# A change to a kernel

A Trainium2 kernel in Tile for eight cores. Each change is traced through the code before it is run; then its result is given, and at the end why.

## The inputs

From the reference program:

~~~python
kernel_name = 'mk_rec_standalone_d1_rec_r8_6376e6'
_drawn_inputs = setup_float32
def setup_float32(seed: int=0):
    np.random.seed(seed)
    _w = jnp.asarray
    def _rec_inputs():
        import jax
        import jax.numpy as jnp
        _rk = jax.random.key(0)
        r_x = -0.00103678 + 1.00048 * jax.random.normal(jax.random.fold_in(_rk, 1), (512, 40, 16), jnp.float32)
        return r_x
    r_x = _rec_inputs()
    def _L0_rec_setup():
        import jax, jax.numpy as jnp
        import numpy as np
        B, M, D = (256, 40, 16)
        LAYERS = [128, 128, 128]
        key = jax.random.key(0)
        ks = jax.random.split(key, 8)
        s = 0.05
        x = jax.random.normal(ks[0], (B, M, D), jnp.float32)
        w0 = jax.random.normal(ks[1], (128, M * M), jnp.float32) * s
        b0 = jax.random.normal(ks[2], (128,), jnp.float32) * s
        w1 = jax.random.normal(ks[3], (128, 64 * M), jnp.float32) * s
        b1 = jax.random.normal(ks[4], (128,), jnp.float32) * s
        w2 = jax.random.normal(ks[5], (128, 64 * M), jnp.float32) * s
        b2 = jax.random.normal(ks[6], (128,), jnp.float32) * s
        wl = jax.random.normal(ks[7], (1, 64 * 3), jnp.float32) * s
        return {'x': x, 'w0': w0, 'b0': b0, 'w1': w1, 'b1': b1, 'w2': w2, 'b2': b2, 'wl': wl}
    _L0_rec_all = _L0_rec_setup()
    _L0_rec_in = {k: v for k, v in _L0_rec_all.items() if k in ('w0', 'b0', 'w1', 'b1', 'w2', 'b2', 'wl')}
    del _L0_rec_all
    return {'r_x': r_x, 'L0_rec_w0': _L0_rec_in['w0'], 'L0_rec_b0': _L0_rec_in['b0'], 'L0_rec_w1': _L0_rec_in['w1'], 'L0_rec_b1': _L0_rec_in['b1'], 'L0_rec_w2': _L0_rec_in['w2'], 'L0_rec_b2': _L0_rec_in['b2'], 'L0_rec_wl': _L0_rec_in['wl']}
def setup_float32(seed=0):
    import zlib
    import numpy as np
    out = dict(_drawn_inputs(seed))
    spreads = {}
    factors = {'L0_rec_b2': 8.0}
    for name, (base, spread) in spreads.items():
        noise = np.random.default_rng([zlib.crc32(name.encode()), seed]).standard_normal(out[name].shape)
        drawn = base * np.exp(spread * noise) if base else spread * noise
        out[name] = jnp.asarray(drawn.astype(out[name].dtype))
    for name, factor in factors.items():
        out[name] = (out[name] * factor).astype(out[name].dtype)
    return out
def setup_inputs():
    return {k: jnp.asarray(v).astype(jnp.bfloat16) for k, v in setup_float32(0).items()}
~~~

## The kernel

This version passes the check below.

~~~python
from concourse import mybir, bass
BF = mybir.dt.bfloat16
F32 = mybir.dt.float32
MUL = mybir.AluOpType.mult
ADD = mybir.AluOpType.add
EQ = mybir.AluOpType.is_equal
RELU = mybir.ActivationFunctionType.Relu
AX = mybir.AxisListType
def input_shard_spec():
    return {"r_x": (("core_a", "core_b", "hbm"), None, None),
            "L0_rec_w1": ("hbm", ("core_a", "core_b"))}
def _ap(ap, off, dims):
    return bass.AP(ap.tensor, ap.offset + off, [list(ap.ap[0])] + dims)
def kernel(tc, ins, outs):
    nc = tc.nc
    x, out = ins["r_x"], outs[0]
    w0, w1, w2 = ins["L0_rec_w0"], ins["L0_rec_w1"], ins["L0_rec_w2"]
    b0, b1, b2 = ins["L0_rec_b0"], ins["L0_rec_b1"], ins["L0_rec_b2"]
    wl = ins["L0_rec_wl"]
    M, D, H = 40, 16, 512
    xs = [nc.dram_tensor(f"xs{c}", [M, H], BF) for c in range(2)]
    with tc.sbuf_pool(name="cst", bufs=1) as cp, \
            tc.sbuf_pool(name="zp", bufs=14) as zp, \
            tc.sbuf_pool(name="tp", bufs=2) as tpool, \
            tc.tile_pool(name="ps", bufs=1, space=bass.MemoryType.PSUM) as pp, \
            tc.manual_schedule():
        xt = x.rearrange("b m d -> m b d")
        XT = [cp.tile([128, H], BF, name=f"XT{c}") for c in range(2)]
        XB = [cp.tile([128, 5, H], BF, name=f"XB{c}") for c in range(2)]
        W0n = cp.tile([128, 1600], BF, name="W0n")
        W1n = cp.tile([64, 640], BF, name="W1n")
        W1x = cp.tile([128, 320], BF, name="W1x")
        W1e = cp.tile([128, 8, 320], BF, name="W1e")
        W2n = cp.tile([128, 1280], BF, name="W2n")
        bias = cp.tile([128, 3], F32, name="bias")
        bias_b = cp.tile([128, 3], BF, name="bias_b")
        WL = cp.tile([128, 10, 4], BF, name="WL")
        act0 = cp.tile([128, 2], BF, name="act0")
        WZ = cp.tile([128, H], BF, name="WZ")
        nc.vector.memset(XT[0][:], 0.0)
        nc.vector.memset(act0[:], 0.0)
        nc.vector.memset(WZ[:], 0.0)
        nc.vector.memset(XT[1][:], 0.0)
        nc.vector.memset(WL[:], 0.0)
        def xsv(c):
            return xs[c][:, :].rearrange("m (b d) -> m b d", d=D)
        def xb_load(eng, c, t0, t1):
            h = xs[c][:, :]
            src = bass.AP(h.tensor, h.offset + t0 * H, [[0, 16], [5 * H, 8], [1, (t1 - t0) * H]])
            eng.dma_start(out=XB[c][:, t0:t1, :], in_=src)
        with nc.allow_non_contiguous_dma(reason="transposing and tiny loads"):
            def xt_load(eng, c):
                eng.dma_start(out=XT[c][0:40, :].rearrange("m (b d) -> m b d", d=D), in_=xt[:, 32 * c:32 * c + 32, :])
            xt_load(nc.scalar, 0)
            nc.scalar.activation(out=act0[:, 0:1], in_=act0[:, 1:2], func=RELU)
            nc.sync.dma_start(out=xsv(0), in_=xt[:, 0:32, :])
            nc.sync.dma_start(out=W0n[:], in_=w0[:, :])
            nc.sync.dma_start(out=xsv(1), in_=xt[:, 32:64, :])
            nc.sync.dma_start(out=bias_b[:, 0:1], in_=b0[:].unsqueeze(1))
            nc.sync.dma_start(out=bias_b[:, 1:2], in_=b1[:].unsqueeze(1))
            b2h = b2[64:128]
            nc.sync.dma_start(out=bias_b[:, 2:3], in_=bass.AP(b2h.tensor, b2h.offset, [[0, 2], [1, 64], [1, 1]]))
            nc.sync.dma_start(out=W1n[:], in_=w1[:, :])
            xb_load(nc.sync, 0, 2, 4)
            xt_load(nc.sync, 1)
            xb_load(nc.sync, 1, 0, 2)
            xb_load(nc.sync, 1, 2, 4)
            xb_load(nc.sync, 0, 4, 5)
            xb_load(nc.sync, 1, 4, 5)
            for hf in range(2):
                nc.sync.dma_start(out=W2n[64 * hf:64 * hf + 64, :], in_=w2[64:128, 1280 * hf:1280 * hf + 1280])
            wlh = wl[:, :]
            for l in range(2):
                src = bass.AP(wlh.tensor, wlh.offset + 64 * l, [[1, 64], [0, 4], [1, 1]])
                nc.sync.dma_start(out=_ap(WL[64:128], 16 * l, [[5, 4], [1, 1]]), in_=src)
            for hf in range(2):
                src = bass.AP(wlh.tensor, wlh.offset + 128, [[1, 64], [0, 2], [1, 1]])
                nc.sync.dma_start(out=_ap(WL[64 * hf:64 * hf + 64], 32 + hf, [[6, 2], [1, 1]]), in_=src)
        ones = cp.tile([128, 128], BF, name="ones")
        nc.gpsimd.memset(ones[:], 1.0)
        def sel(out_ap, in_ap, pattern, base):
            nc.gpsimd.affine_select(out=out_ap, in_=in_ap, compare_op=EQ, fill=0.0, base=base,
                                    pattern=pattern, channel_multiplier=1)
        SX = cp.tile([128, 6, 128], BF, name="SX")
        v16 = ones[:].rearrange("k (a b) -> k a b", b=8)
        v8 = ones[:, 0:64].rearrange("k (a b) -> k a b", b=8)
        vc0 = ones[:, 0:64].rearrange("k (a u b) -> k a u b", a=2, u=4)
        vc1 = ones[:, 0:64].rearrange("k (b a u) -> k b a u", a=2, u=4)
        def s16(i):
            return SX[:, i, :].rearrange("k (a b) -> k a b", b=8)
        ident = cp.tile([128, 128], BF, name="ident")
        sel(ident[:], ones[:], [[-1, 128]], 0)
        sel(s16(0), v16, [[-1, 16], [0, 8]], -4)
        sel(s16(2), v16, [[0, 16], [-5, 8]], 0)
        sel(s16(3), v16, [[0, 16], [-5, 8]], -1)
        sel(s16(1), v16, [[-1, 16], [0, 8]], -24)
        sel(SX[:, 4, 0:64].rearrange("k (a b) -> k a b", b=8), v8, [[-5, 8], [0, 8]], -4)
        sel(SX[:, 4, 64:128].rearrange("k (a u b) -> k a u b", a=2, u=4), vc0, [[-20, 2], [-1, 4], [0, 8]], 0)
        sel(SX[:, 5, 0:64].rearrange("k (a b) -> k a b", b=8), v8, [[0, 8], [-5, 8]], -4)
        sel(SX[:, 5, 64:128].rearrange("k (b a u) -> k b a u", a=2, u=4), vc1, [[0, 8], [-20, 2], [-1, 4]], 0)
        WT0 = cp.tile([128, 9, 128], BF, name="WT0")
        WT2 = cp.tile([128, 20, 64], BF, name="WT2")
        X0 = [[cp.tile([128, H], BF, name=f"X0_{c}{q}") for q in range(2)] for c in range(2)]
        E0 = [cp.tile([128, H], BF, name=f"E0_{c}") for c in range(2)]
        y = pp.tile([4, 256], F32, name="y", tag="y", bufs=1)
        yfirst = [True]
        def wtile(shape=(128, H), dt=F32):
            return pp.tile(list(shape), dt, name="w", tag="w", bufs=5)
        def selmm(c, i):
            p = wtile()
            nc.tensor.matmul(p[:], lhsT=SX[:, i, :], rhs=XT[c][:], start=True, stop=True)
            return p
        def warm(n):
            p = wtile()
            for _ in range(n):
                nc.tensor.matmul(p[:], lhsT=WZ[:, 0:128], rhs=WZ[:], start=True, stop=True)
        warm(3)
        warm(3)
        SP = cp.tile([128, 2, 128], BF, name="SP")
        for g in range(4):
            for v in ((0, 1) if g < 2 else (1,)):
                sel(SP[32 * g:32 * g + 32, v, :].rearrange("k (a b) -> k a b", b=8),
                    v16[32 * g:32 * g + 32], [[-1, 16], [0, 8]], -16 * v)
        nc.gpsimd.tensor_copy(bias[:], bias_b[:])
        for i, dst in ((0, X0[0][0][:]), (2, XB[0][:, 0, :]), (3, XB[0][:, 1, :]), (1, X0[0][1][:])):
            p = selmm(0, i)
            nc.scalar.copy(dst, p[:])
        W = W0n[:]
        WE = cp.tile([128, 128], BF, name="WE")
        nc.gpsimd.tensor_copy(WE[:, 0:64].rearrange("o (a b) -> o a b", b=8), _ap(W, 164, [[200, 8], [5, 8]]))
        for ga in range(2):
            nc.gpsimd.tensor_copy(WE[:, 64 + 32 * ga:96 + 32 * ga].rearrange("o (u g v) -> o u g v", g=2, v=4),
                                  _ap(W, 800 * ga, [[40, 4], [20, 2], [1, 4]]))
        for h0 in (4, 24):
            o = _ap(W, 40 * h0, [[40, 16], [20, 2], [1, 4]])
            nc.vector.tensor_tensor(out=o, in0=o, in1=_ap(W, h0, [[1, 16], [800, 2], [40, 4]]), op=ADD)
        for g in range(2):
            o = _ap(W, 165 + 20 * g, [[200, 8], [5, 3], [1, 4]])
            nc.vector.tensor_tensor(out=o, in0=o, in1=_ap(W, 204 + 800 * g, [[5, 8], [200, 3], [40, 4]]), op=ADD)
        def wtrans(pt, i, src):
            nc.tensor.transpose(pt[:, i, :], src, ident[:])
        L0T = [(q, t) for q in range(2) for t in range(4)]
        pa = wtile((128, 5, 128), BF)
        for k in range(5):
            q, t = L0T[k]
            wtrans(pa, k, _ap(W, 40 * (4 + 20 * q) + t, [[5, 128]]))
        nc.scalar.copy(WT0[:, 0:5, :], pa[:])
        pa = wtile((128, 4, 128), BF)
        for k in range(5, 8):
            q, t = L0T[k]
            wtrans(pa, k - 5, _ap(W, 40 * (4 + 20 * q) + t, [[5, 128]]))
        wtrans(pa, 3, WE[:])
        nc.scalar.copy(WT0[:, 5:9, :], pa[:])
        def zt(G):
            return zp.tile([128, 4, H], BF, name="z", tag="z")
        def dmul(P, c, t0, t1):
            z = zp.tile([128, 4, H], BF, name="z", tag="z")
            G = t1 - t0
            nc.vector.tensor_tensor(out=z[:, 0:G, :], in0=P[:].unsqueeze(1).broadcast_to([128, G, H]),
                                    in1=XB[c][:, t0:t1, :], op=MUL)
            return [z[:, k, :] for k in range(G)]
        def pmul(P, c, t):
            z = zp.tile([128, H], BF, name="zg", tag="zg")
            nc.gpsimd.tensor_tensor(out=z[:], in0=P[:], in1=XB[c][:, t, :], op=MUL)
            return z[:]
        def acc_tile(shape=(128, H)):
            return pp.tile(list(shape), F32, name="acc", tag="acc", bufs=2)
        def layer0_products(c, ppe1):
            res = {}
            res[(0, 0)], res[(0, 1)] = dmul(X0[c][0], c, 0, 2)
            res[(1, 0)] = pmul(X0[c][1], c, 0)
            (res[(1, 1)],) = dmul(X0[c][1], c, 1, 2)
            res[(0, 2)], res[(0, 3)] = dmul(X0[c][0], c, 2, 4)
            res[(1, 2)], res[(1, 3)] = dmul(X0[c][1], c, 2, 4)
            z = zp.tile([128, H], BF, name="ze", tag="ze")
            nc.vector.tensor_tensor(out=z[:], in0=E0[c][:], in1=ppe1[:], op=MUL)
            res["e"] = z[:]
            return res
        def layer0_mm(acc, res, keys, first, last):
            for n, k in enumerate(keys):
                i = 8 if k == "e" else L0T.index(k)
                nc.tensor.matmul(acc[:], lhsT=WT0[:, i, :], rhs=res[k], start=(first and n == 0),
                                 stop=(last and n == len(keys) - 1))
        ORD = [(0, 0), (0, 1), (1, 1), (0, 2), (0, 3), (1, 0), (1, 2), (1, 3), "e"]
        def relu(l, acc):
            T = tpool.tile([128, H], BF, name="T", tag="T", bufs=4)
            nc.scalar.activation(out=T[:], in_=acc[:], func=RELU, bias=bias[:, l:l + 1])
            return T
        def dup(l, acc):
            T = tpool.tile([128, H], BF, name="T2", tag="T2", bufs=2)
            nc.scalar.activation(out=T[64:128, :], in_=acc[0:64, :], func=RELU, bias=bias[0:64, l:l + 1])
            return T
        def replicate(T, T2=None):
            ps = [None] * 4
            for q in (0, 2, 1, 3):
                ps[q] = wtile()
                g, v = q // 2, q % 2
                S = T
                if T2 is not None and v == 1:
                    g, S = g + 2, T2
                nc.tensor.matmul(ps[q][:], lhsT=SP[32 * g:32 * g + 32, v, :], rhs=S[32 * g:32 * g + 32, :],
                                 start=True, stop=True)
            return ps
        def evac(p):
            P = tpool.tile([128, H], BF, name="P", tag="P", bufs=8)
            nc.scalar.copy(P[:], p[:])
            return P
        def wldot(lhsT, rhs, last=False):
            nc.tensor.matmul(y[:], lhsT=lhsT, rhs=rhs, start=yfirst[0], stop=last)
            yfirst[0] = False
        def direct(l, c, T):
            for hf in range(2):
                wldot(WL[64:128, 4 * l + 2 * c + hf, :], T[64:128, 256 * hf:256 * hf + 256])
        def w2_group(g):
            p = [wtile((128, 10, 64), BF) for _ in range(2)]
            for k in range(10):
                q, t = divmod(k, 5)
                for hf in range(2):
                    r = slice(64 * hf, 64 * hf + 64)
                    nc.tensor.transpose(p[hf][:, k, :], _ap(W2n[r], 640 * q + t, [[5, 128]]), ident[r, r])
            for hf in range(2):
                nc.scalar.copy(WT2[:, 10 * hf:10 * hf + 10, :], p[hf][:])
        def products(P, c, q):
            r = dmul(P[q], c, 0, 4)
            return [r, pmul(P[q], c, 4)]
        def mm1(acc, q, res, ts, st, sp):
            for n, t in enumerate(ts):
                z = res[q][1] if t == 4 else res[q][0][t]
                for hf in range(2):
                    nc.tensor.matmul(acc[64 * hf:64 * hf + 64, :], lhsT=W1e[:, 2 * q + hf, 64 * t:64 * t + 64],
                                     rhs=z, start=(st and n == 0),
                                     stop=(sp and n == len(ts) - 1), skip_group_check=True)
        def mm2(acc, q, res, ts, st, sp):
            for n, t in enumerate(ts):
                z = res[q][1] if t == 4 else res[q][0][t]
                for hf in range(2):
                    nc.tensor.matmul(acc[64 * hf:64 * hf + 64, :], lhsT=WT2[:, 5 * q + t, :],
                                     rhs=z[:, 256 * hf:256 * hf + 256], start=(st and n == 0),
                                     stop=(sp and n == len(ts) - 1), skip_group_check=True)
        DV = list(range(4))
        def ev(dst, p):
            nc.scalar.copy(dst[:], p[:])
        p = wtile((128, 5, 64), BF)
        for t in range(5):
            nc.tensor.transpose(p[:, t, :], _ap(W1n[:], t, [[5, 128]]), ident[0:64, 0:64])
        ev(E0[0], selmm(0, 4))
        nc.scalar.copy(W1x[:], p[:].rearrange("p t o -> p (t o)"))
        e1 = selmm(0, 5)
        res0 = layer0_products(0, e1)
        w1cc = tc.collective(replica_groups=[list(range(8))], shared_outs=[W1e[:]], sems=1)
        cc = w1cc.__enter__()
        (w1sem,) = cc.sems
        cc.remote_dma_broadcast_einops(W1e[:], W1x[:], remote_sem=w1sem, repeat="R p f -> S p R f")
        acc0 = acc_tile()
        layer0_mm(acc0, res0, ORD[0:3], True, False)
        ev(X0[1][0], selmm(1, 0))
        ev(X0[1][1], selmm(1, 1))
        layer0_mm(acc0, res0, ORD[3:5], False, False)
        layer0_mm(acc0, res0, ORD[5:], False, True)
        T = relu(0, acc0)
        ev(E0[1], selmm(1, 4))
        e1 = selmm(1, 5)
        res1 = layer0_products(1, e1)
        cc.wait_inc(w1sem, 16, acquire=[W1e[:]])
        w1cc.__exit__(None, None, None)
        acc0b = acc_tile()
        layer0_mm(acc0b, res1, ORD[0:3], True, False)
        ps = replicate(T)
        PA = [evac(ps[0]), evac(ps[1])]
        layer0_mm(acc0b, res1, ORD[3:], False, True)
        PA.append(evac(ps[2]))
        PA.append(evac(ps[3]))
        TB = relu(0, acc0b)
        accA = acc_tile()
        rA = []
        rA.append(products(PA, 0, 0))
        mm1(accA, 0, rA, DV, True, False)
        rA.append(products(PA, 0, 1))
        psB = replicate(TB)
        mm1(accA, 1, rA, DV, False, False)
        mm1(accA, 0, rA, [4], False, False)
        PB = [evac(psB[q]) for q in range(4)]
        rA.append(products(PA, 0, 2))
        mm1(accA, 2, rA, DV, False, False)
        mm1(accA, 1, rA, [4], False, False)
        rA.append(products(PA, 0, 3))
        mm1(accA, 3, rA, DV, False, False)
        mm1(accA, 2, rA, [4], False, False)
        mm1(accA, 3, rA, [4], False, True)
        TA1 = relu(1, accA)
        TA2 = dup(1, accA)
        accB = acc_tile()
        rB = []
        rB.append(products(PB, 1, 0))
        mm1(accB, 0, rB, DV, True, False)
        rB.append(products(PB, 1, 1))
        mm1(accB, 1, rB, DV, False, False)
        psA = replicate(TA1, TA2)
        PA1 = [evac(psA[q]) for q in range(4)]
        mm1(accB, 0, rB, [4], False, False)
        rB.append(products(PB, 1, 2))
        mm1(accB, 2, rB, DV, False, False)
        mm1(accB, 1, rB, [4], False, False)
        w2_group(0)
        rB.append(products(PB, 1, 3))
        mm1(accB, 3, rB, DV, False, False)
        mm1(accB, 2, rB, [4], False, False)
        mm1(accB, 3, rB, [4], False, True)
        TB1 = relu(1, accB)
        a2A = acc_tile((128, 256))
        r2A = []
        r2A.append(products(PA1, 0, 0))
        mm2(a2A, 0, r2A, DV, True, False)
        r2A.append(products(PA1, 0, 1))
        psB = replicate(TB1)
        mm2(a2A, 1, r2A, DV, False, False)
        mm2(a2A, 0, r2A, [4], False, False)
        PB1 = [evac(psB[q]) for q in range(4)]
        for q in (2, 3):
            r2A.append(products(PA1, 0, q))
            mm2(a2A, q, r2A, DV, False, False)
            mm2(a2A, q - 1, r2A, [4], False, False)
        mm2(a2A, 3, r2A, [4], False, True)
        direct(0, 0, T)
        direct(0, 1, TB)
        direct(1, 0, TA1)
        direct(1, 1, TB1)
        def finish(c, acc):
            R = tpool.tile([128, 256], BF, name="R", tag="R", bufs=2)
            nc.scalar.activation(out=R[:], in_=acc[:], func=RELU, bias=bias[:, 2:3])
            wldot(WL[:, 8 + c, :], R[:], last=(c == 1))
        a2B = acc_tile((128, 256))
        r2B = []
        r2B.append(products(PB1, 1, 0))
        mm2(a2B, 0, r2B, DV, True, False)
        finish(0, a2A)
        for q in (1, 2, 3):
            r2B.append(products(PB1, 1, q))
            mm2(a2B, q - 1, r2B, [4], False, False)
            if q == 3:
                mm2(a2B, 3, r2B, [4], False, False)
            mm2(a2B, q, r2B, DV, False, q == 3)
        finish(1, a2B)
        mine = cp.tile([4, 16], BF, name="mine")
        every = cp.tile([4, 8, 16], BF, name="every")
        with nc.allow_low_precision(reason="final value is bf16"):
            nc.vector.tensor_reduce(out=mine[:], in_=y[:].rearrange("q (b d) -> q b d", d=D), op=ADD, axis=AX.X)
        with tc.collective(replica_groups=[list(range(8))], shared_outs=[every[:]], sems=1) as cc:
            (recv,) = cc.sems
            cc.remote_dma_broadcast_einops(every[:], mine[:], remote_sem=recv, repeat="R p f -> S p R f")
            cc.wait_inc(recv, 16, acquire=[every[:]])
        nc.sync.dma_start(out=out[:, :].rearrange("(r q b) one -> q r (b one)", r=8, q=4), in_=every[:])
~~~

## The check

Each version is built for the chip and then run in the instruction-level simulator with its race detector on. The run must end, and the outputs must be finite and agree with the reference within bounds. A version can fail by a data race, a semaphore race, a deadlock, NaN or inf, wrong values, a read of memory that it has not written, or a refusal by the build. The simulator fills memory that was never written with NaN and refuses most reads of bytes that still belong to an earlier tile. Tile gives a tile its slot at its first write; tiles of one tag take their slots in the order in which the code first writes them, while other ready work may be reordered; a deadlock over slots is found when the kernel is built.

## Change 1, to the kernel above

~~~diff
--- before.py
+++ after.py
@@ -8,7 +8,8 @@
 AX = mybir.AxisListType
 def input_shard_spec():
     return {"r_x": (("core_a", "core_b", "hbm"), None, None),
-            "L0_rec_w1": ("hbm", ("core_a", "core_b"))}
+            "L0_rec_w1": ("hbm", ("core_a", "core_b")),
+            "L0_rec_w2": (None, ("core_a", "core_b"))}
 def _ap(ap, off, dims):
     return bass.AP(ap.tensor, ap.offset + off, [list(ap.ap[0])] + dims)
 def kernel(tc, ins, outs):
@@ -31,17 +32,20 @@
         W1n = cp.tile([64, 640], BF, name="W1n")
         W1x = cp.tile([128, 320], BF, name="W1x")
         W1e = cp.tile([128, 8, 320], BF, name="W1e")
-        W2n = cp.tile([128, 1280], BF, name="W2n")
+        W2n = cp.tile([64, 640], BF, name="W2n")
+        W2x = cp.tile([128, 320], BF, name="W2x")
+        W2e = cp.tile([128, 8, 320], BF, name="W2e")
         bias = cp.tile([128, 3], F32, name="bias")
         bias_b = cp.tile([128, 3], BF, name="bias_b")
-        WL = cp.tile([128, 10, 4], BF, name="WL")
+        wls = cp.tile([128, 3], BF, name="wls")
+        WL = cp.tile([128, 3, 32], BF, name="WL")
         act0 = cp.tile([128, 2], BF, name="act0")
         WZ = cp.tile([128, H], BF, name="WZ")
         nc.vector.memset(XT[0][:], 0.0)
         nc.vector.memset(act0[:], 0.0)
         nc.vector.memset(WZ[:], 0.0)
         nc.vector.memset(XT[1][:], 0.0)
-        nc.vector.memset(WL[:], 0.0)
+        nc.vector.memset(wls[:], 0.0)
         def xsv(c):
             return xs[c][:, :].rearrange("m (b d) -> m b d", d=D)
         def xb_load(eng, c, t0, t1):
@@ -56,26 +60,21 @@
             nc.sync.dma_start(out=xsv(0), in_=xt[:, 0:32, :])
             nc.sync.dma_start(out=W0n[:], in_=w0[:, :])
             nc.sync.dma_start(out=xsv(1), in_=xt[:, 32:64, :])
+            xb_load(nc.sync, 0, 2, 4)
+            xt_load(nc.sync, 1)
+            nc.sync.dma_start(out=W1n[:], in_=w1[:, :])
+            xb_load(nc.sync, 1, 0, 2)
+            xb_load(nc.sync, 1, 2, 4)
             nc.sync.dma_start(out=bias_b[:, 0:1], in_=b0[:].unsqueeze(1))
             nc.sync.dma_start(out=bias_b[:, 1:2], in_=b1[:].unsqueeze(1))
             b2h = b2[64:128]
             nc.sync.dma_start(out=bias_b[:, 2:3], in_=bass.AP(b2h.tensor, b2h.offset, [[0, 2], [1, 64], [1, 1]]))
-            nc.sync.dma_start(out=W1n[:], in_=w1[:, :])
-            xb_load(nc.sync, 0, 2, 4)
-            xt_load(nc.sync, 1)
-            xb_load(nc.sync, 1, 0, 2)
-            xb_load(nc.sync, 1, 2, 4)
             xb_load(nc.sync, 0, 4, 5)
             xb_load(nc.sync, 1, 4, 5)
-            for hf in range(2):
-                nc.sync.dma_start(out=W2n[64 * hf:64 * hf + 64, :], in_=w2[64:128, 1280 * hf:1280 * hf + 1280])
+            nc.sync.dma_start(out=W2n[:], in_=w2[64:128, :])
             wlh = wl[:, :]
-            for l in range(2):
-                src = bass.AP(wlh.tensor, wlh.offset + 64 * l, [[1, 64], [0, 4], [1, 1]])
-                nc.sync.dma_start(out=_ap(WL[64:128], 16 * l, [[5, 4], [1, 1]]), in_=src)
-            for hf in range(2):
-                src = bass.AP(wlh.tensor, wlh.offset + 128, [[1, 64], [0, 2], [1, 1]])
-                nc.sync.dma_start(out=_ap(WL[64 * hf:64 * hf + 64], 32 + hf, [[6, 2], [1, 1]]), in_=src)
+            nc.sync.dma_start(out=wls[64:128, :], in_=bass.AP(wlh.tensor, wlh.offset, [[1, 64], [64, 3], [1, 1]]))
+            nc.sync.dma_start(out=wls[0:64, 2:3], in_=bass.AP(wlh.tensor, wlh.offset + 128, [[1, 64], [1, 1]]))
         ones = cp.tile([128, 128], BF, name="ones")
         nc.gpsimd.memset(ones[:], 1.0)
         def sel(out_ap, in_ap, pattern, base):
@@ -99,11 +98,10 @@
         sel(SX[:, 5, 0:64].rearrange("k (a b) -> k a b", b=8), v8, [[0, 8], [-5, 8]], -4)
         sel(SX[:, 5, 64:128].rearrange("k (b a u) -> k b a u", a=2, u=4), vc1, [[0, 8], [-20, 2], [-1, 4]], 0)
         WT0 = cp.tile([128, 9, 128], BF, name="WT0")
-        WT2 = cp.tile([128, 20, 64], BF, name="WT2")
         X0 = [[cp.tile([128, H], BF, name=f"X0_{c}{q}") for q in range(2)] for c in range(2)]
         E0 = [cp.tile([128, H], BF, name=f"E0_{c}") for c in range(2)]
-        y = pp.tile([4, 256], F32, name="y", tag="y", bufs=1)
-        yfirst = [True]
+        y = pp.tile([128, 256], F32, name="y", tag="y", bufs=1)
+        yfirst = [True] * 4
         def wtile(shape=(128, H), dt=F32):
             return pp.tile(list(shape), dt, name="w", tag="w", bufs=5)
         def selmm(c, i):
@@ -121,7 +119,6 @@
             for v in ((0, 1) if g < 2 else (1,)):
                 sel(SP[32 * g:32 * g + 32, v, :].rearrange("k (a b) -> k a b", b=8),
                     v16[32 * g:32 * g + 32], [[-1, 16], [0, 8]], -16 * v)
-        nc.gpsimd.tensor_copy(bias[:], bias_b[:])
         for i, dst in ((0, X0[0][0][:]), (2, XB[0][:, 0, :]), (3, XB[0][:, 1, :]), (1, X0[0][1][:])):
             p = selmm(0, i)
             nc.scalar.copy(dst, p[:])
@@ -167,7 +164,11 @@
             return pp.tile(list(shape), F32, name="acc", tag="acc", bufs=2)
         def layer0_products(c, ppe1):
             res = {}
-            res[(0, 0)], res[(0, 1)] = dmul(X0[c][0], c, 0, 2)
+            if c == 0:
+                (res[(0, 0)],) = dmul(X0[c][0], c, 0, 1)
+                (res[(0, 1)],) = dmul(X0[c][0], c, 1, 2)
+            else:
+                res[(0, 0)], res[(0, 1)] = dmul(X0[c][0], c, 0, 2)
             res[(1, 0)] = pmul(X0[c][1], c, 0)
             (res[(1, 1)],) = dmul(X0[c][1], c, 1, 2)
             res[(0, 2)], res[(0, 3)] = dmul(X0[c][0], c, 2, 4)
@@ -205,21 +206,19 @@
             P = tpool.tile([128, H], BF, name="P", tag="P", bufs=8)
             nc.scalar.copy(P[:], p[:])
             return P
-        def wldot(lhsT, rhs, last=False):
-            nc.tensor.matmul(y[:], lhsT=lhsT, rhs=rhs, start=yfirst[0], stop=last)
-            yfirst[0] = False
-        def direct(l, c, T):
-            for hf in range(2):
-                wldot(WL[64:128, 4 * l + 2 * c + hf, :], T[64:128, 256 * hf:256 * hf + 256])
-        def w2_group(g):
-            p = [wtile((128, 10, 64), BF) for _ in range(2)]
-            for k in range(10):
-                q, t = divmod(k, 5)
+        def wldot(q, lhsT, rhs, last=False):
+            nc.tensor.matmul(y[32 * q:32 * q + 32, :], lhsT=lhsT, rhs=rhs, start=yfirst[q], stop=last,
+                             skip_group_check=True)
+            yfirst[q] = False
+        def direct(l, Ts):
+            for c, T in enumerate(Ts):
                 for hf in range(2):
-                    r = slice(64 * hf, 64 * hf + 64)
-                    nc.tensor.transpose(p[hf][:, k, :], _ap(W2n[r], 640 * q + t, [[5, 128]]), ident[r, r])
-            for hf in range(2):
-                nc.scalar.copy(WT2[:, 10 * hf:10 * hf + 10, :], p[hf][:])
+                    wldot(2 * c + hf, WL[64:128, l, :], T[64:128, 256 * hf:256 * hf + 256])
+        def wshare(n, x, eng):
+            p = wtile((128, 5, 64), BF)
+            for t in range(5):
+                nc.tensor.transpose(p[:, t, :], _ap(n[:], t, [[5, 128]]), ident[0:64, 0:64])
+            nc.scalar.copy(x[:], p[:].rearrange("p t o -> p (t o)"))
         def products(P, c, q):
             r = dmul(P[q], c, 0, 4)
             return [r, pmul(P[q], c, 4)]
@@ -234,50 +233,50 @@
             for n, t in enumerate(ts):
                 z = res[q][1] if t == 4 else res[q][0][t]
                 for hf in range(2):
-                    nc.tensor.matmul(acc[64 * hf:64 * hf + 64, :], lhsT=WT2[:, 5 * q + t, :],
+                    nc.tensor.matmul(acc[64 * hf:64 * hf + 64, :], lhsT=W2e[:, 2 * q, 64 * t:64 * t + 64],
                                      rhs=z[:, 256 * hf:256 * hf + 256], start=(st and n == 0),
                                      stop=(sp and n == len(ts) - 1), skip_group_check=True)
         DV = list(range(4))
         def ev(dst, p):
             nc.scalar.copy(dst[:], p[:])
-        p = wtile((128, 5, 64), BF)
-        for t in range(5):
-            nc.tensor.transpose(p[:, t, :], _ap(W1n[:], t, [[5, 128]]), ident[0:64, 0:64])
         ev(E0[0], selmm(0, 4))
-        nc.scalar.copy(W1x[:], p[:].rearrange("p t o -> p (t o)"))
         e1 = selmm(0, 5)
         res0 = layer0_products(0, e1)
-        w1cc = tc.collective(replica_groups=[list(range(8))], shared_outs=[W1e[:]], sems=1)
-        cc = w1cc.__enter__()
-        (w1sem,) = cc.sems
-        cc.remote_dma_broadcast_einops(W1e[:], W1x[:], remote_sem=w1sem, repeat="R p f -> S p R f")
         acc0 = acc_tile()
         layer0_mm(acc0, res0, ORD[0:3], True, False)
         ev(X0[1][0], selmm(1, 0))
         ev(X0[1][1], selmm(1, 1))
+        wshare(W1n, W1x, None)
         layer0_mm(acc0, res0, ORD[3:5], False, False)
+        ev(E0[1], selmm(1, 4))
         layer0_mm(acc0, res0, ORD[5:], False, True)
+        w1cc = tc.collective(replica_groups=[list(range(8))], shared_outs=[W1e[:], W2e[:]], sems=2)
+        cc = w1cc.__enter__()
+        w1sem, w2sem = cc.sems
+        cc.remote_dma_broadcast_einops(W1e[:], W1x[:], remote_sem=w1sem, repeat="R p f -> S p R f")
+        nc.gpsimd.tensor_copy(bias[:], bias_b[:])
         T = relu(0, acc0)
-        ev(E0[1], selmm(1, 4))
+        T2 = dup(0, acc0)
         e1 = selmm(1, 5)
         res1 = layer0_products(1, e1)
         cc.wait_inc(w1sem, 16, acquire=[W1e[:]])
-        w1cc.__exit__(None, None, None)
         acc0b = acc_tile()
         layer0_mm(acc0b, res1, ORD[0:3], True, False)
-        ps = replicate(T)
-        PA = [evac(ps[0]), evac(ps[1])]
+        ps = replicate(T, T2)
+        PA = [evac(ps[q]) for q in range(4)]
         layer0_mm(acc0b, res1, ORD[3:], False, True)
-        PA.append(evac(ps[2]))
-        PA.append(evac(ps[3]))
         TB = relu(0, acc0b)
+        TB2 = dup(0, acc0b)
         accA = acc_tile()
         rA = []
         rA.append(products(PA, 0, 0))
         mm1(accA, 0, rA, DV, True, False)
         rA.append(products(PA, 0, 1))
-        psB = replicate(TB)
         mm1(accA, 1, rA, DV, False, False)
+        psB = replicate(TB, TB2)
+        wshare(W2n, W2x, None)
+        cc.remote_dma_broadcast_einops(W2e[:], W2x[:], remote_sem=w2sem, repeat="R p f -> S p R f")
+        nc.gpsimd.tensor_copy(WL[:], wls[:].unsqueeze(2).broadcast_to([128, 3, 32]))
         mm1(accA, 0, rA, [4], False, False)
         PB = [evac(psB[q]) for q in range(4)]
         rA.append(products(PA, 0, 2))
@@ -294,14 +293,14 @@
         rB.append(products(PB, 1, 0))
         mm1(accB, 0, rB, DV, True, False)
         rB.append(products(PB, 1, 1))
-        mm1(accB, 1, rB, DV, False, False)
+        mm1(accB, 1, rB, [0, 1], False, False)
         psA = replicate(TA1, TA2)
+        mm1(accB, 1, rB, [2, 3], False, False)
         PA1 = [evac(psA[q]) for q in range(4)]
         mm1(accB, 0, rB, [4], False, False)
         rB.append(products(PB, 1, 2))
         mm1(accB, 2, rB, DV, False, False)
         mm1(accB, 1, rB, [4], False, False)
-        w2_group(0)
         rB.append(products(PB, 1, 3))
         mm1(accB, 3, rB, DV, False, False)
         mm1(accB, 2, rB, [4], False, False)
@@ -309,6 +308,8 @@
         TB1 = relu(1, accB)
         a2A = acc_tile((128, 256))
         r2A = []
+        cc.wait_inc(w2sem, 16, acquire=[W2e[:]])
+        w1cc.__exit__(None, None, None)
         r2A.append(products(PA1, 0, 0))
         mm2(a2A, 0, r2A, DV, True, False)
         r2A.append(products(PA1, 0, 1))
@@ -321,14 +322,14 @@
             mm2(a2A, q, r2A, DV, False, False)
             mm2(a2A, q - 1, r2A, [4], False, False)
         mm2(a2A, 3, r2A, [4], False, True)
-        direct(0, 0, T)
-        direct(0, 1, TB)
-        direct(1, 0, TA1)
-        direct(1, 1, TB1)
+        direct(0, (T, TB))
+        direct(1, (TA1, TB1))
         def finish(c, acc):
             R = tpool.tile([128, 256], BF, name="R", tag="R", bufs=2)
             nc.scalar.activation(out=R[:], in_=acc[:], func=RELU, bias=bias[:, 2:3])
-            wldot(WL[:, 8 + c, :], R[:], last=(c == 1))
+            for hf in range(2):
+                r = slice(64 * hf, 64 * hf + 64)
+                wldot(2 * c + hf, WL[r, 2, :], R[r, :], last=True)
         a2B = acc_tile((128, 256))
         r2B = []
         r2B.append(products(PB1, 1, 0))
@@ -341,12 +342,12 @@
                 mm2(a2B, 3, r2B, [4], False, False)
             mm2(a2B, q, r2B, DV, False, q == 3)
         finish(1, a2B)
-        mine = cp.tile([4, 16], BF, name="mine")
-        every = cp.tile([4, 8, 16], BF, name="every")
+        mine = cp.tile([128, 16], BF, name="mine")
+        every = cp.tile([128, 8, 16], BF, name="every")
         with nc.allow_low_precision(reason="final value is bf16"):
             nc.vector.tensor_reduce(out=mine[:], in_=y[:].rearrange("q (b d) -> q b d", d=D), op=ADD, axis=AX.X)
         with tc.collective(replica_groups=[list(range(8))], shared_outs=[every[:]], sems=1) as cc:
             (recv,) = cc.sems
-            cc.remote_dma_broadcast_einops(every[:], mine[:], remote_sem=recv, repeat="R p f -> S p R f")
+            cc.remote_dma_broadcast_einops(every[0:128:32], mine[0:128:32], remote_sem=recv, repeat="R p f -> S p R f")
             cc.wait_inc(recv, 16, acquire=[every[:]])
-        nc.sync.dma_start(out=out[:, :].rearrange("(r q b) one -> q r (b one)", r=8, q=4), in_=every[:])
+        nc.sync.dma_start(out=out[:, :].rearrange("(r q b) one -> q r (b one)", r=8, q=4), in_=every[0:128:32])
~~~

### Trace

1. Hunks in order.
 - Shard spec: `L0_rec_w2` is split by columns over `("core_a", "core_b")`, giving [128, 640] per core.
 - Tiles: `W2n` [64,640]; new `W2x` and `W2e`; new `wls`; `WL` [128,3,32]; the zeroing memset moves from `WL` to `wls`.
 - DMAs: reordered; one `W2n` load; two `wls` loads.
 - `WT2` removed; `y` becomes [128,256]; `yfirst` becomes a list of four.
 - The `bias` copy moves from before the first selections to after the W1 broadcast.
 - `layer0_products`: for c == 0 one two-slice `dmul` becomes two.
 - `wldot`, `direct`, `finish`: one PSUM quadrant per output row; `wshare` replaces `w2_group`.
 - `mm2` reads `W2e[:, 2 * q, 64 * t:64 * t + 64]`.
 - Main sequence: one collective with two semaphores; `dup(0, ...)` for both halves; moved evacuations and matmuls.
 - Tail: `mine` and `every` on 128 partitions, moved as `[0:128:32]`.

2. W2 indices. The old code placed w2 rows 64..127, columns 640*Q + t + 5j, in `WT2[:, 5*Q+t, :]`, with Q = 2*hf + q. Now each core loads `w2[64:128, :]`, 64 x 640, for its own column block. `wshare` transposes columns t, t+5, ..., t+635 into `p[:, t, :]`, so `W2x` holds t-major blocks of 64.
 Is rank 2*q the holder of block q? W1 splits columns over the same axis pair and rows over `hbm`, and `mm1` reads `W1e[:, 2 * q + hf, ...]`, so rank = 2*block + hbm. Both hbm ranks hold the same w2 block, and slot 2q is correct for q = 0..3. The largest column read is 4 + 5*127 = 639, inside 640.

3. `wls` and `WL`. `wls` is zeroed on Vector. `wls[64:128, :]` then takes wl[p + 64j], with maximum 63 + 128 = 191 of 192, and `wls[0:64, 2:3]` takes wl[128 + p]. The GpSimd copy repeats each value 32 times. Are any bytes unwritten? `wls[0:64, 0:2]` stays zero from the memset, and all 3 x 32 entries of `WL` are written before `direct`. Layer l reads `WL[64:128, l, :]` = wl[64l + p], as before. `finish` reads column 2 on both halves, both wl[128 + p]. The copy is SBUF to SBUF, so GpSimd may run it.

4. `y` groups. Old row 2c+hf is now quadrant 2c+hf. `direct(0, (T, TB))` visits q = 0, 1, 2, 3 with `yfirst[q]` True each time; `direct(1, ...)` and `finish` use False. Does the second start wipe the first quadrant? The Trainium skill's PSUM page says `first_mm` clears bits over the bank times only the quadrants written, and that groups in different quadrants of one bank are independent. M = 32 covers exactly one quadrant, so quadrant 0 keeps its bits when quadrant 1 starts. All 128 rows of `y` get written, so the reduce meets no unwritten row.

5. Row tiles in `finish`. With hf = 0, K is partitions 0..63 into quadrant 2c; with hf = 1, K is 64..127 into quadrant 2c+1, the same bank back to back. Is that a bank conflict? The PSUM page quotes a vendor warning that different row tiles must not access one bank at the same time, while the measured collision is for different row tiles in one bank and one quadrant. Here the two outputs are in different quadrants.
 Quadrant 0 was last written from row tile 64 by `direct(1, ...)`. Between that and `finish(0, a2A)` stands `mm2(a2B, 0, r2B, DV, True, False)`: eight matmuls over all 128 rows. The matmul page says matmuls start and complete in program order. Nothing here meets the measured condition, but the broader warning leaves some risk.
 Output bases 0/32/64/96 are legal column tiles; operand bases 0 and 64 are legal row tiles.

6. Layer-0 `dup`. `T2` holds `relu(acc[0:64] + bias[0:64])` on partitions 64..127. `replicate(T, T2)` uses T2 only for v == 1, reading partitions 64..95 and 96..127 against `SP[..., 1, :]`, which is built for all four groups. The old call used T[0:64] with the same selection, so values match. Tag T2 has two slots and three tiles; `TA2` reuses the first, whose last reader, `replicate(T, T2)`, is far earlier. Tag T holds T, TB, TA1, TB1 in four slots.

7. `bias`. Its first readers are `T = relu(0, acc0)` and `T2`, both written after the new copy. On GpSimd the copy follows the W1 broadcast, which needs `W1x`, copied by Scalar in `wshare`. That Scalar copy precedes `relu`, so no cycle forms.

8. PSUM slots, tag w with 5. After `e1` (c = 0) come selmm(1,0), selmm(1,1), the W1 `p`, selmm(1,4), then `e1` (c = 1), which can take the first `e1`'s slot. That one's reader is the "e" product in `res0`, already queued on Vector, and it needs only `E0[0]`. Then four `ps` take slots freed before; the four `psB` and the W2 `p` take the second `e1` slot and the four of `ps`, freed by PA evacuations.
 Scalar runs PA copies, TB, TB2, the W2x copy, then PB copies; PE reaches the W2 transposes without needing PB. The four `psA` then need the W2x copy and PB copies already in the queue, and the last `psB` needs a PB copy and PA1. Each closes. Banks: 5 + 2 + 1 = 8.

9. z slots: `res0` now takes 5, `res1` 4, then 4 per product group. The 15th tile, `rB[1]`, waits for readers of z number 1 in acc0, which are issued much earlier. Tag P has 8: PA and PB fill it, and PA1 reuses PA after the last `products(PA, 0, 3)`.

10. Collective. `w1sem, w2sem = cc.sems` gives each broadcast its own semaphore, with a wait of 16 each, the same amount as the passing W1 wait for eight senders. Could W2 increments meet the W1 wait? No, the semaphores differ. `W2e` is in `shared_outs` from entry, so peers may write after entry, and nothing reads it before `cc.wait_inc(w2sem, 16, acquire=[W2e[:]])`, which precedes the first `mm2`.
 For W2 on GpSimd: `pmul` for rA[1] stands before the broadcast and needs PA and `XB[0]`; W2x needs TB/TB2 ahead on Scalar, which need `res1`, already issued. All cores run the same order, so no core waits on a later peer action. The code inside the collective calls is not shown.

11. Tail. `mine[0:128:32]` has 4 partitions at step 32, the distinct rows 0, 32, 64, 96. The one-row partition step rule on the SBUF page is for compute engines, and these operands go only to DMAs; their partition move is in dim 0. `every[0:128:32]` is [4,8,16], matching the output view. Unwritten partitions of `every` are never read. Whether the broadcast helper takes a stepped partition slice is unseen.

12. Remaining places. `mm1(accB, 1, rB, [0, 1], ...)` and `[2, 3]` cover the same four terms, with no start or stop. XB loads still follow the `xsv` writes they read, and Tile tracks those. SBUF grows by only a few KiB.

13. Weighing. Indices, groups, slots and semaphores all close. The riskiest new access is the pair of `finish` matmuls from two row tiles into one bank, closed by `y[32 * q:32 * q + 32, :]`, which puts them in different quadrants; next is the stepped remote DMA. A pass is forecast.

Verdict before the run: it passes the check (chance of passing: 82 in 100).

### Result

The version failed with a data race.

~~~text
concourse.bass_interp.WorkerRaceCondition: Worker process crashed during simulation: 1 (exit code 1), 3 (exit code 1), 4 (exit code 1), 5 (exit code 1), 6 (exit code 1), 8 (exit code 1)
Worker 1 raised bass_rust.PsumBankConflict: PSUM bank conflict (core 0): PE WRITE(y_168) and the earlier PE WRITE(y_168) both use PSUM bank 0, partitions 0-31, and nothing orders them: the earlier instruction is PE instruction #388 and engine PE is only synchronized with PE instructions through #378. PSUM collision: two Tensor Engine matmuls from different row tiles (stationary operands at SBUF partitions 64 and 0, tiling mode 64x32) write the same PSUM bank quadrant (partitions 0-31 and 0-31) without ordering. The PE array runs different row tiles of one tiling mode concurrently; on trn2 this [cut]
Prior Instruction I-555 :  PE Matmult out=[dt.float32@y_168_set:[[256, 32], [1, 256]]] in=[dt.bfloat16@T_398_set+32768:[[512, 64], [1, 256]], dt.bfloat16@WL_122_set+6176:[[96, 64], [1, 32]]] start_tensor_calc=False stop_tensor_calc=False tile_size=(64, 32) tile_position=(64, 0) ldweights=False  layer=timed_kernel
Current Instruction I-574 :  PE Matmult wait:S[Activation_88]>=37 out=[dt.float32@y_168_set:[[256, 32], [1, 256]]] in=[dt.bfloat16@R_572_set:[[256, 64], [1, 256]], dt.bfloat16@WL_122_set+64:[[96, 64], [1, 32]]] start_tensor_calc=False stop_tensor_calc=True tile_size=(64, 32) tile_position=(0, 0) ldweights=False  layer=timed_kernel
Prior Instruction Traceback:
File "kernel.py", line 326, in kernel
direct(1, (TA1, TB1))
File "kernel.py", line 216, in direct
wldot(2 * c + hf, WL[64:128, l, :], T[64:128, 256 * hf:256 * hf + 256])
File "kernel.py", line 210, in wldot
nc.tensor.matmul(y[32 * q:32 * q + 32, :], lhsT=lhsT, rhs=rhs, start=yfirst[q], stop=last,
Current Instruction T
~~~

## Trying a fix

The message, cut in its middle and at its end, reports two matmuls into bank 0, partitions 0-31 of `y`. The prior, I-555, comes from `direct(1, (TA1, TB1))`, stationary at partition 64, tile position (64, 0). The current, I-574, has `R` as moving operand and stationary at partition 0, tile position (0, 0). That matches `finish(0, a2A)` with `hf` 0, whose `WL[r, 2, :]` the change brought in. Both use mode 64x32. Step 5 noticed this pair but leaned on queue order; PE is synchronized only through #378, before #388. Quadrant 2 repeats the pair in `finish(1, a2B)`. The last dot must leave row tile 0 of that mode while keeping the halves apart. Half-zero weights over all 128 rows do that, and restore the full-row finish after 64-row `direct` that the passing kernel had.

~~~diff
--- before.py
+++ after.py
@@ -38,6 +38,6 @@
         bias = cp.tile([128, 3], F32, name="bias")
         bias_b = cp.tile([128, 3], BF, name="bias_b")
-        wls = cp.tile([128, 3], BF, name="wls")
-        WL = cp.tile([128, 3, 32], BF, name="WL")
+        wls = cp.tile([128, 4], BF, name="wls")
+        WL = cp.tile([128, 4, 32], BF, name="WL")
         act0 = cp.tile([128, 2], BF, name="act0")
         WZ = cp.tile([128, H], BF, name="WZ")
@@ -74,6 +74,6 @@
             nc.sync.dma_start(out=W2n[:], in_=w2[64:128, :])
             wlh = wl[:, :]
-            nc.sync.dma_start(out=wls[64:128, :], in_=bass.AP(wlh.tensor, wlh.offset, [[1, 64], [64, 3], [1, 1]]))
-            nc.sync.dma_start(out=wls[0:64, 2:3], in_=bass.AP(wlh.tensor, wlh.offset + 128, [[1, 64], [1, 1]]))
+            nc.sync.dma_start(out=wls[64:128, 0:3], in_=bass.AP(wlh.tensor, wlh.offset, [[1, 64], [64, 3], [1, 1]]))
+            nc.sync.dma_start(out=wls[0:64, 3:4], in_=bass.AP(wlh.tensor, wlh.offset + 128, [[1, 64], [1, 1]]))
         ones = cp.tile([128, 128], BF, name="ones")
         nc.gpsimd.memset(ones[:], 1.0)
@@ -277,5 +277,5 @@
         wshare(W2n, W2x, None)
         cc.remote_dma_broadcast_einops(W2e[:], W2x[:], remote_sem=w2sem, repeat="R p f -> S p R f")
-        nc.gpsimd.tensor_copy(WL[:], wls[:].unsqueeze(2).broadcast_to([128, 3, 32]))
+        nc.gpsimd.tensor_copy(WL[:], wls[:].unsqueeze(2).broadcast_to([128, 4, 32]))
         mm1(accA, 0, rA, [4], False, False)
         PB = [evac(psB[q]) for q in range(4)]
@@ -329,6 +329,5 @@
             nc.scalar.activation(out=R[:], in_=acc[:], func=RELU, bias=bias[:, 2:3])
             for hf in range(2):
-                r = slice(64 * hf, 64 * hf + 64)
-                wldot(2 * c + hf, WL[r, 2, :], R[r, :], last=True)
+                wldot(2 * c + hf, WL[:, 3 - hf, :], R[:], last=True)
         a2B = acc_tile((128, 256))
         r2B = []
~~~

`WL` column 3 holds the last weights on rows 0 to 63 and column 2 on rows 64 to 127; the memset leaves the other halves zero. So `3 - hf` picks the same sums, and `R` is written in full. All `finish` matmuls become full-row, so no two row tiles of one mode meet in a quadrant. `WL` grows by 64 bytes per partition. The stepped exchange of `every` built, but may still hide a fault behind this one; the passing kernel's precedent outweighs that. Chance of passing: 85 in 100.

The patched version passed the check.

The run confirms that half-zero weights over all 128 rows remove the conflict and keep the values in bounds; it was not run on a chip. "Quadrant 2 repeats the pair" holds for row tiles only: that `R` reads `a2B`, after `direct`, so its wait should order them. "Must leave row tile 0" is too strong: contracting all rows in `direct` is another place. The cure gives up the half-height contraction in `finish`.

## Why change 1 failed

The deciding rule is in the message and in the Trainium skill's page on PSUM: different row tiles of one tiling mode that write one bank and quadrant must be synchronized by software. Tile adds nothing between two TensorE accesses to a bank of one tile beyond queue order.

The wait for `R` reaches no further than `a2A`, whose last matmul comes before `direct`. Before the change, the full-height `WL[:, 8 + c, :]` kept `finish` out of the 64-row mode.

The page measured error 1004 or wrong sums for overlapping writes. Three further `direct` and eight `mm2` matmuls stand between these two, so harm on a chip is unclear.

The trace in hindsight. Step 5 went wrong. It named the real pair, then closed it with the eight `mm2` matmuls and "matmuls start and complete in program order". It took start order and matmuls in between for synchronization.

"Nothing here meets the measured condition" is false as far as bank and quadrant go. The sentence that finds the outputs in different quadrants compares only hf = 0 and hf = 1 of `finish`. Listing row tile and quadrant for each `wldot` call shows 64 then 0 on quadrant 0, and again on quadrant 2. The step also did not ask how far the wait for `R` reaches on each of them.

Step 13 repeats the error: `y[32 * q:32 * q + 32, :]` separates the two matmuls of one `finish` from each other, not `finish` from `direct`. The patched version keeps those quadrants and changes only what `finish` contracts. The indices in step 2 stand on recount.

To carry over. When a change splits a full-height matmul into row halves that accumulate in PSUM, list the row tile and quadrant of every matmul into that bank, earlier groups included, and do not take PE queue order as synchronization between different row tiles of one tiling mode on one bank and quadrant. A wait that reaches the earlier matmul does order them.
